# Perceiver attention, two layers of triangular-solve attention, and a mixture of experts

A Trainium2 kernel in raw Bass, and a series of changes to it. Each change is traced through the code, then its result is given.

The kernel runs a perceiver stage, then two layers of a linear attention whose 32-row triangular systems are solved on chip, then a routed expert stage. In the middle part, the tensor, scalar, Pool and vector engines all walk the one list `STEPS`, handling the two groups `u` of a pair at every step. Each pair goes through `prep` (norm, projections, keys), `solve` (gram matrices, level-by-level solve, output) and `out` (output projection and gated feed-forward). Banks 0 to 3 serve `prep` and `out` as `b0` and `b1`, banks 4 to 7 serve `solve`, and buffers such as `yn[u]`, `act_g[u]`, `ss[u]` and `rstd[u]` are reused by every pair. Hand-written semaphores with counts that grow by pair and group order the engines.

## The inputs

The reference program's inputs, by name, type and shape:

~~~text
x: float32 [64, 32, 128]
ctx_1024: float32 [64, 257, 128]
L0_xattn_w1: float32 [128, 512]
L0_xattn_b1: float32 [512]
L0_xattn_w2: float32 [512, 128]
L0_xattn_b2: float32 [128]
L0_xattn_g1: float32 [128]
L0_xattn_beta1: float32 [128]
L0_xattn_g2: float32 [128]
L0_xattn_beta2: float32 [128]
L0_xattn_g3: float32 [128]
L0_xattn_beta3: float32 [128]
L0_attn_Wq: float32 [2, 128, 128]
L0_attn_Wk: float32 [2, 128, 128]
L0_attn_Wv: float32 [2, 128, 128]
L0_attn_Wb: float32 [2, 128, 8]
L0_attn_Wo: float32 [2, 128, 128]
L0_attn_onorm_w: float32 [2, 16]
L0_attn_norm1_w: float32 [2, 128]
L0_attn_norm2_w: float32 [2, 128]
L0_attn_Wg: float32 [2, 128, 704]
L0_attn_Wd: float32 [2, 352, 128]
L0_attn_final_norm_w: float32 [128]
L0_ffn_gate_w: float32 [32, 128]
L0_ffn_gate_bias: float32 [32]
L0_ffn_w_gate: float32 [32, 64, 128]
L0_ffn_w_up: float32 [32, 64, 128]
L0_ffn_w_down: float32 [32, 128, 64]
L0_ffn_sh_gate: float32 [128, 128]
L0_ffn_sh_up: float32 [128, 128]
L0_ffn_sh_down: float32 [128, 128]
~~~

## The kernel

This version passes the check below. Parts that the changes do not touch are left out, as marked.

~~~python
from contextlib import ExitStack
import concourse.bass as bass
from concourse import mybir
F32 = mybir.dt.float32
I32 = mybir.dt.int32
BF16 = mybir.dt.bfloat16
ALU = mybir.AluOpType
ACT = mybir.ActivationFunctionType
AX = mybir.AxisListType
P = 128
D = 128
NJ = 16
GT = 4
GW = GT * D
NU = 2
IT = NJ // (GT * NU)
NA, S = 4, 32
KEYS = 257
FFC = 4
L = 2
H, DK = 8, 16
NG = NJ // GT
B32 = 32
NB = GT * H
SYS = NB * B32
LEVELS = (2, 4, 8, 16)
QKVB = 3 * D + H
INTER = 352
IC = [(0, 128), (128, 128), (256, 96)]
E = 32
EI = 64
NPAIR = E // 2
NGRP = 8
TOPG = 4
SCALE_ATT = float(D) ** -0.5
EPS_LN, EPS_RMS = 1e-5, 1e-6
NEG = -1e30
RSQRT_MAGIC = float(0x5F3759DF)
REPLACED = -3e38
ROUTE_SCALE = 2.5
# ... lines 41 to 43 left out
class Steps:
    def __init__(self, eng, sem):
        self.eng, self.sem, self.n = eng, sem, 0
    def counted(self, ins):
        ins.then_inc(self.sem, 1)
        self.n += 1
        return self.n
    def reached(self, n):
        self.eng.wait_ge(self.sem, n)
    def after(self, ins):
        self.reached(self.counted(ins))
    def end(self):
        self.eng.sem_clear(self.sem)
def need(eng, sem, it, k, per=NU):
    eng.wait_ge(sem, it * per + (k + 1))
def schedule():
    def prep(l, pr):
        kinds = (["ln"] if l == 0 else []) + ["n1", "tr", "pj0", "pj1", "sq", "rs", "kq", "kt0", "kt1"]
        return [(k, l, pr) for k in kinds]
    def solve(l, pr):
        kinds = ["gram0", "gram1", "gram2", "gram3", "xt"]
        for lv in range(len(LEVELS)):
            kinds += [f"y{lv}", f"z{lv}"]
        return [(k, l, pr) for k in kinds + ["u0", "w", "u1", "o", "onorm"]]
    def out(l, pr):
        kinds = ["otr", "wo", "n2", "mtr", "gu0", "gu1", "gu2", "down"] + (["fin"] if l == L - 1 else [])
        return [(k, l, pr) for k in kinds]
    steps = []
    for l in range(L):
        for pr in range(2):
            steps += prep(l, pr) + solve(l, pr) + out(l, pr)
    return steps
STEPS = schedule()
def perceiver(nc, x, ctx_t, ctx_z, ctx_last, rows, cols, w1, w2, wqkvb, wo, wgu, wd, gate_t, gate_bias,
              we_gate, we_up, we_down, sh_gate, sh_up, sh_down, ident_in, causal_in, spread_in, before_in, out):
    with ExitStack() as stack:
        def sb(name, shape, dt=F32):
            return stack.enter_context(nc.sbuf_tensor(name, shape, dt))
        def sem(name):
            return stack.enter_context(nc.semaphore(name))
        psum = stack.enter_context(nc.psum_tensor("psum", [P, 8 * 512], F32))
        banks = [psum[:, i * 512:(i + 1) * 512] for i in range(8)]
        ident = sb("ident", [P, P])
        causal = sb("causal", [P, S])
        spread = sb("spread", [96, NPAIR * P], BF16)
        before = sb("before", [P, NGRP * NGRP])
        rowv = sb("rowv", [P, 8, D])
# ... lines 91 to 104 left out
        XA = sb("XA", [P, NJ * D])
        x_mid = nc.dram_tensor("x_mid", (P, NJ * D), F32, kind="Internal").ap()
        X = sb("X", [P, NJ * D])
        R = sb("R", [P, NJ * D])
        zlast = sb("zlast", [P, NJ * D])
        NRING = 8
# ... lines 111 to 114 left out
        y = [yr[u][:, 0:GT, :] for u in range(NU)]
        yn = [sb(f"yn{u}", [P, GT, D]) for u in range(NU)]
        r = [yr[u][:, GT:2 * GT, :] for u in range(NU)]
        yT = [sb(f"yT{u}", [P, GW]) for u in range(NU)]
# ... lines 119 to 133 left out
        NT = NU * GT
# ... lines 135 to 146 left out
        def carve(flat):
            at = [0]
            def take(shape, parts=P, dt=F32):
# ... lines 150 to 155 left out
                if dt is not F32:
                    piece = piece.bitcast(dt)
                if len(shape) == 1:
                    return piece
                names = "abc"[:len(shape)]
                return piece.rearrange(f"p ({' '.join(names)}) -> p {' '.join(names)}",
                                       **{k: v for k, v in zip(names, shape)})
            return take
        take = carve(arena[:, :])
        BQ = [take((2 * GW,)) for g in range(NG)]
        KT = [[take((GW,)) for par in range(2)] for g in range(NG)]
        VB = [take((GW,)) for g in range(NG)]
        TT = [take((SYS,)) for k in range(NU)]
        NL = [take((SYS,)) for k in range(NU)]
        BD = [take((SYS,)) for k in range(NU)]
        XX = BQ
        OFF = [mid[:, k * 2 * SYS:(k + 1) * 2 * SYS] for k in range(NU)]
        YS = [zlast[:, k * GW:(k + 1) * GW] for k in range(NU)]
        UU = [zlast[:, (NU + k) * GW:(NU + k + 1) * GW] for k in range(NU)]
# ... lines 175 to 178 left out
        NH = GT * 2 * H
# ... lines 180 to 194 left out
        cmid = [take((GW,), E, BF16) for u in range(NU)]
        act_g = [act_o[:, u * GW:(u + 1) * GW] for u in range(NU)]
        scrap = [sb(f"scrap{u}", [P, 1]) for u in range(NU)]
        scrap2 = [sb(f"scrap2{u}", [P, 1]) for u in range(NU)]
        act_gu = [hT[u][:, 0, :] for u in range(NU)]
        act_a = [hT[u][:, 1, :] for u in range(NU)]
        x_in, const_in, zlast_in, w_in = sem("x_in"), sem("const_in"), sem("zlast_in"), sem("w_in")
        ring_in = [sem(f"ring_in{i}") for i in range(NRING)]
        consts_made, gb1s_made = sem("consts_made"), sem("gb1s_made")
        dve_steps, pool_steps = sem("dve_steps"), sem("pool_steps")
        a_var, a_rstd, a_norm, a_scaled = sem("a_var"), sem("a_rstd"), sem("a_norm"), sem("a_scaled")
        a_y, a_tr, a_yT = sem("a_y"), sem("a_tr"), sem("a_yT")
        sa_scores, sa_shift, sa_exp, sa_pT, sa_out = (sem("sa_scores"), sem("sa_shift"), sem("sa_exp"),
                                                      sem("sa_pT"), sem("sa_out"))
        ca_scores, ca_max, ca_exp, ca_tr, ca_pT, ca_out = (sem("ca_scores"), sem("ca_max"), sem("ca_exp"),
                                                           sem("ca_tr"), sem("ca_pT"), sem("ca_out"))
        ff_up, ff_h, ff_out, ff_res = sem("ff_up"), sem("ff_h"), sem("ff_out"), sem("ff_res")
        x_fin, x_done, x_out, x_home, masks_made, d_steps = sem("x_fin"), sem("x_done"), sem("x_out"), sem("x_home"), sem("masks_made"), sem("d_steps")
        d_var, d_rstd = sem("d_var"), sem("d_rstd")
        (q_r, q_ss, q_rr, q_h, q_tr, q_hT, q_proj, q_silu, q_sq, q_beta, q_vb, q_k, q_kb, k_tr, k_qtr, k_btr, k_kt, k_bq,
         k_bk) = map(sem, (
             "q_r", "q_ss", "q_rr", "q_h", "q_tr", "q_hT", "q_proj", "q_silu", "q_sq", "q_beta", "q_vb", "q_k", "q_kb",
             "k_tr", "k_qtr", "k_btr", "k_kt", "k_bq", "k_bk"))
        def slots(name):
            return [sem(f"{name}_{k}") for k in range(NU)]
        (g_mm, g_diag, g_off, s_eye, s_x, s_ymm, s_y, s_zmm, s_u0mm, s_u0, s_wmm, s_v1, s_u1mm, s_u1, s_omm, s_osq) = map(
            slots, ("g_mm", "g_diag", "g_off", "s_eye", "s_x", "s_ymm", "s_y", "s_zmm", "s_u0mm", "s_u0", "s_wmm",
                    "s_v1", "s_u1mm", "s_u1", "s_omm", "s_osq"))
        (o_n, o_tr, o_oT, o_wo, r1_ready, m_ss, m_rr, m_h, m_tr, m_hT, m_gu, m_silu, m_a, m_out, r2_ready, f_ss,
         f_rr) = map(sem, (
             "o_n", "o_tr", "o_oT", "o_wo", "r1_ready", "m_ss", "m_rr", "m_h", "m_tr", "m_hT", "m_gu", "m_silu", "m_a",
             "m_out", "r2_ready", "f_ss", "f_rr"))
        e_var, e_rstd, e_h, e_tr, e_hT, e_log, e_sig, e_comb, e_ctr, e_c3, e_mid, e_cf = (
            sem("e_var"), sem("e_rstd"), sem("e_h"), sem("e_tr"), sem("e_hT"), sem("e_log"), sem("e_sig"),
            sem("e_comb"), sem("e_ctr"), sem("e_c3"), sem("e_mid"), sem("e_cf"))
        x_gate, x_silu, x_gu, x_a, x_down = sem("x_gate"), sem("x_silu"), sem("x_gu"), sem("x_a"), sem("x_down")
        e_acc, e_otr, e_xo = sem("e_acc"), sem("e_otr"), sem("e_xo")
        out_done = [sem(f"out_done{u}") for u in range(NU)]
        consts = [(ident, ident_in), (causal, causal_in), (before, before_in),
                  (colv, cols)]
        N_CONST = 16 * (len(consts) + 1 + 1)
# ... lines 236 to 238 left out
        N_WEIGHT = 16 * (len(weights) + len(shared))
        def whole(t):
            if isinstance(t, bass.AP):
                return t
            return t[:, :] if len(t.shape) == 2 else t[:, :, :] if len(t.shape) == 3 else t[:, :, :, :]
        def tile_of(t, it, u, jj):
            return t[:, bass.ds(it * (NU * GW) + (u * GW + jj * D), D)]
        def group_of(t, it, u):
            return t[:, bass.ds(it * (NU * GW) + u * GW, GW)]
        def bc(ap, shape):
            return ap.to_broadcast(shape)
        def gcols(t, g):
            return t[:, g * GW:(g + 1) * GW]
        def even_blocks(t, s):
            return t.rearrange("p (b t s) -> p b t s", t=2, s=s)[:, :, 0, :]
        def system(n):
            half, hp, t2, par = n // 16, n // 4 % 4, n // 2 % 2, n % 2
            return half * 2 + t2, hp * 2 + par
        def head_cols(n):
            t, h = system(n)
            return slice(t * D + h * DK, t * D + (h + 1) * DK)
        block = stack.enter_context(nc.Block())
        @block.sync
        def _(sp):
# ... lines 263 to 267 left out
            def load_ctx(half):
                for n in range(NRING):
                    if half > 0:
                        sp.wait_ge(ca_out, (half - 1) * NT + n + 1)
                    sp.dma_start(zt_ring[:, n, :], ctx_t[half * NRING + n]).then_inc(ring_in[n], 16)
                    sp.dma_start(z_ring[:, n, :], ctx_z[half * NRING + n]).then_inc(ring_in[n], 16)
# ... lines 274 to 283 left out
            for it in range(IT):
                sp.wait_ge(x_done, (it + 1) * NU)
                half = slice(it * NU * GW, (it + 1) * NU * GW)
                sp.dma_start(x_mid[:, half], XA[:, half]).then_inc(x_out, 16)
            sp.wait_ge(x_out, 16 * IT)
            for a in range(NA):
                tb, t0 = a // 2, 16 * (a % 2)
                for s2 in range(2):
                    p0 = tb * 64 + s2 * B32 + t0
                    sp.dma_start(X[p0:p0 + NJ, :].rearrange("j (t d) -> j t d", d=D),
                                 x_mid[a * S + s2:(a + 1) * S:2, :].rearrange("t (j d) -> j t d", d=D)).then_inc(x_home, 16)
            for it in range(IT):
                for u in range(NU):
# ... lines 297 to 308 left out
        def _(pe):
            def transposes(bank, src, u, ready):
                for jj in range(GT):
                    last = pe.transpose(bank[:, jj * D:(jj + 1) * D], src[u][:, jj, :], ident[:, :])
                last.then_inc(ready, 1)
# ... lines 314 to 338 left out
                def scores(n):
                    u, jj = divmod(n, GT)
                    need(pe, a_yT, it, NU + u, per=3 * NU)
                    pe.wait_ge(ring_in[n], 32 * it + 32)
                    for a in range(NA):
                        last = pe.matmul(banks[n % 2][a * S:a * S + S, 0:KEYS],
                                         yT[u][:, jj * D + a * S:jj * D + a * S + S],
                                         zt_ring[:, n, a * KEYS:(a + 1) * KEYS], start=True, stop=True)
                    last.then_inc(ca_scores, 1)
                def turn(n):
                    need(pe, ca_exp, it, n, per=NT)
                    for c in range(2):
                        last = pe.transpose(banks[2 + n % 2][:, c * P:(c + 1) * P], pc[:, n, c * P:(c + 1) * P],
                                            ident[:, :])
                    last.then_inc(ca_tr, 1)
                def attend(n):
                    u, jj = divmod(n, GT)
                    need(pe, ca_pT, it, n, per=NT)
                    for a in range(NA):
                        for c in range(2):
                            last = pe.matmul(banks[4 + u][a * S:a * S + S, jj * D:(jj + 1) * D],
                                             pcT[:, n, c * P + a * S:c * P + a * S + S],
                                             z_ring[:, n, (c * NA + a) * D:(c * NA + a + 1) * D],
                                             start=(c == 0), stop=(c == 1))
                    last.then_inc(ca_out, 1)
# ... lines 364 to 388 left out
            def solve_y(k, lv, g):
                s = LEVELS[lv]
                for n in range(NB):
                    for c in range(4):
                        rows_ = slice(c * B32, (c + 1) * B32)
                        sys_ = slice(n * B32, (n + 1) * B32)
                        last = pe.matmul(
                            banks[4 + 2 * k][rows_, n * DK:(n + 1) * DK].rearrange("p (b s) -> p b s", s=s),
                            NL[k][rows_, sys_], even_blocks(XX[g][rows_, sys_], s), start=True, stop=True)
                return last
            def solve_z(k):
                for n in range(NB):
                    for c in range(4):
                        rows_ = slice(c * B32, (c + 1) * B32)
                        last = pe.matmul(banks[5 + 2 * k][rows_, n * DK:(n + 1) * DK],
                                         TT[k][rows_, n * B32:(n + 1) * B32],
                                         YS[k][rows_, n * DK:(n + 1) * DK], start=True, stop=True)
                return last
            def gram(k, g, q):
                half, hpp = divmod(q, 2)
                for m in range(4):
                    t, par = half * 2 + m // 2, m % 2
                    for c in range(4):
                        tb, s2 = divmod(c, 2)
                        for hh in range(2):
                            rows_ = slice((hpp * 2 + hh) * B32, (hpp * 2 + hh + 1) * B32)
                            width = (2 - tb) * 2 * B32
                            q0 = ((t * 2 + s2) * 2 + tb) * 2 * B32
                            last = pe.matmul(
                                banks[4 + 2 * k + hh][c * B32:(c + 1) * B32, m * D:m * D + width],
                                KT[g][par][rows_, t * D + c * B32:t * D + (c + 1) * B32],
                                BQ[g][rows_, q0:q0 + width], start=True, stop=True)
                return last
            def blocks(bank, lhs, rhs, pairs_, fresh=None):
                for n in range(NB):
                    for c, (row, col) in enumerate(pairs_):
                        first = True if fresh is None else fresh and n == 0
                        last = pe.matmul(bank[col * B32:(col + 1) * B32, head_cols(n)],
                                         lhs[row * B32:(row + 1) * B32, n], rhs[row * B32:(row + 1) * B32, head_cols(n)],
                                         start=first, stop=True, skip_group_check=fresh is not None)
                return last
            def by_pair(bank, jj):
                return bank[:, jj * D:(jj + 1) * D].rearrange("p (s b q) -> p b s q", s=2, b=2)
            def of_systems(t):
                return t.rearrange("p (n q) -> p n q", q=B32)
            for kind, l, pr in STEPS:
                pi = l * 2 + pr
                for u in range(NU):
                    g = pr * NU + u
                    i = l * NG + g
                    b0, b1 = banks[2 * u], banks[2 * u + 1]
                    s0, s1_ = banks[4 + 2 * u], banks[5 + 2 * u]
                    if kind == "tr":
                        pe.wait_ge(q_h, i + 1)
                        if i >= NU:
                            pe.wait_ge(k_bk, i - NU + 1)
                        transposes(b0, yn, u, q_tr)
                    elif kind in ("pj0", "pj1"):
                        part = int(kind[2])
# ... lines 448 to 451 left out
                        for jj in range(2):
                            col = (part * 2 + jj) * D
                            last = pe.matmul((b0, b1)[jj][:, 0:QKVB], yT[u][:, col:col + D], wqkvb_sb[:, l, :],
                                             start=True, stop=True)
                        last.then_inc(q_proj, 1)
                    elif kind == "kt0":
                        pe.wait_ge(q_k, i + 1)
                        for jj in range(GT):
                            last = pe.transpose(b0[:, jj * D:(jj + 1) * D], qkv[u][:, jj, D:2 * D], ident[:, :])
                        last.then_inc(k_tr, 1)
                        for jj in range(GT):
                            last = pe.transpose(by_pair(b1, jj), qkv[u][:, jj, 0:D], ident[:, :])
                        last.then_inc(k_qtr, 1)
                    elif kind == "kt1":
                        pe.wait_ge(q_kb, i + 1)
                        pe.wait_ge(k_kt, i + 1)
                        for jj in range(GT):
                            last = pe.transpose(by_pair(b0, jj), act_g[u][:, jj * D:(jj + 1) * D], ident[:, :])
                        last.then_inc(k_btr, 1)
                    elif kind[:4] == "gram":
                        q = int(kind[4])
                        if q == 0:
                            pe.wait_ge(k_bk, i + 1)
                            if i >= NU:
                                pe.wait_ge(o_n, i - NU + 1)
                        else:
                            pe.wait_ge(g_off[u], pi * 4 + q)
                        gram(u, g, q).then_inc(g_mm[u], 1)
                    elif kind[0] == "y":
                        lv = int(kind[1])
                        pe.wait_ge(s_x[u], pi * 5 + lv + 1)
                        if lv == 0:
                            pe.wait_ge(g_off[u], pi * 4 + 4)
                        solve_y(u, lv, g).then_inc(s_ymm[u], 1)
                    elif kind[0] == "z":
                        lv = int(kind[1])
                        pe.wait_ge(s_y[u], pi * 4 + lv + 1)
                        solve_z(u).then_inc(s_zmm[u], 1)
                    elif kind == "u0":
                        pe.wait_ge(s_x[u], pi * 5 + 5)
                        pe.wait_ge(q_vb, i + 1)
                        blocks(s0, of_systems(TT[u]), VB[g], ((0, 0), (1, 1))).then_inc(s_u0mm[u], 1)
                    elif kind == "w":
                        pe.wait_ge(s_u0[u], pi + 1)
                        off = OFF[u].rearrange("p (n c q) -> p n c q", c=2, q=B32)
                        blocks(s0, off[:, :, 1, :], UU[u], ((0, 2), (1, 3)), fresh=True)
                        blocks(s1_, off[:, :, 0, :], UU[u], ((0, 2), (1, 3))).then_inc(s_wmm[u], 1)
                        blocks(s0, of_systems(BD[u]), UU[u], ((0, 0), (1, 1)))
                    elif kind == "u1":
                        pe.wait_ge(s_v1[u], pi + 1)
                        for n in range(NB):
                            for c in (2, 3):
                                rows_ = slice(c * B32, (c + 1) * B32)
                                last = pe.matmul(s1_[rows_, head_cols(n)], TT[u][rows_, n * B32:(n + 1) * B32],
                                                 YS[u][rows_, head_cols(n)], start=True, stop=True)
                        last.then_inc(s_u1mm[u], 1)
                    elif kind == "o":
                        pe.wait_ge(s_u1[u], pi + 1)
                        blocks(s0, of_systems(BD[u]), UU[u], ((2, 2), (3, 3)), fresh=False).then_inc(s_omm[u], 1)
                    elif kind == "otr":
                        pe.wait_ge(o_n, i + 1)
                        pe.wait_ge(k_bk, i + 1)
                        if i >= NU:
                            pe.wait_ge(r2_ready, i - NU + 1)
                        transposes(b0, yn, u, o_tr)
                    elif kind == "wo":
                        pe.wait_ge(o_oT, i + 1)
                        for jj in range(GT):
                            last = pe.matmul(b1[:, jj * D:(jj + 1) * D], yT[u][:, jj * D:(jj + 1) * D], wo_sb[:, l, :],
                                             start=True, stop=True)
                        last.then_inc(o_wo, 1)
                    elif kind == "mtr":
                        pe.wait_ge(m_h, i + 1)
                        transposes(b0, yn, u, m_tr)
                    elif kind[:2] == "gu":
                        c = int(kind[2])
                        f0, fn = IC[c]
                        if c == 0:
                            pe.wait_ge(m_hT, i + 1)
                        else:
                            pe.wait_ge(m_silu, 3 * pi * NU + (c - 1) * NU + u + 1)
                        pe.matmul(b0[0:fn, :], wgu_sb[:, l, f0:f0 + fn], yT[u][:, :], start=True, stop=True)
                        if c > 0:
                            pe.wait_ge(m_a, 3 * pi * NU + (c - 1) * NU + u + 1)
                        pe.matmul(b1[0:fn, :], wgu_sb[:, l, INTER + f0:INTER + f0 + fn], yT[u][:, :],
                                  start=True, stop=True).then_inc(m_gu, 1)
                    elif kind == "down":
                        pe.wait_ge(m_a, 3 * pi * NU + 2 * NU + u + 1)
                        for jj in range(GT):
                            for c, (f0, fn) in enumerate(IC):
                                last = pe.matmul(b0[:, jj * D:(jj + 1) * D], hm[u][0:fn, c, jj * D:(jj + 1) * D],
                                                 wd_sb[0:fn, l, c, :], start=(c == 0), stop=(c == 2))
                        last.then_inc(m_out, 1)
            with pe.Fori(0, IT) as it:
                for u in range(NU):
                    need(pe, e_h, it, u)
                    transposes(banks[4 * u], yn, u, e_tr)
                for u in range(NU):
                    need(pe, e_hT, it, u)
# ... lines 551 to 554 left out
                def gate_up(p, u):
                    n = (p + 1) * NU + u
                    if n >= NU:
                        need(pe, x_a, it, n - NU, per=(NPAIR + 1) * NU)
                    w = p % (NPAIR + 1)
                    pe.matmul(banks[4 * u][:, :], weg_sb[:, w, :], yT[u][:, :], start=True, stop=True)
                    last = pe.matmul(banks[4 * u + 1][:, :], weu_sb[:, w, :], yT[u][:, :], start=True, stop=True)
                    if p >= 0:
                        last = pe.matmul(banks[4 * u + 2][:, :], spread[:, p * P:(p + 1) * P], c3[u][:, :],
                                         start=True, stop=True)
                    last.then_inc(x_gate, 1)
                def down(p, u):
                    n = (p + 1) * NU + u
                    need(pe, x_a, it, n, per=(NPAIR + 1) * NU)
                    pe.matmul(banks[4 * u + 3][:, :], wed_sb[:, p % (NPAIR + 1), :], act_a[u][:, :],
                              start=(p == -1), stop=(p == NPAIR - 1), skip_group_check=True).then_inc(x_down, 1)
# ... lines 571 to 589 left out
                for u in range(NU):
                    need(pe, e_acc, it, u)
                    for jj in range(GT):
                        last = pe.transpose(banks[4 * u][:, jj * D:(jj + 1) * D], r[u][:, jj, :], ident[:, :])
                    last.then_inc(e_otr, 1)
        @block.scalar
        def _(act):
            def copy(out_, in_, scale=1.0):
                return act.activation(out_, in_, ACT.Copy, scale=scale)
# ... lines 599 to 625 left out
            def squares(src, u, done):
                for jj in range(GT):
                    last = act.activation(act_g[u][:, jj * D:(jj + 1) * D], src[:, jj * D:(jj + 1) * D], ACT.Square,
                                          scale=float(D) ** -0.5, accum_out=ss[u][:, jj:jj + 1])
                last.then_inc(done, 1)
            act.wait_ge(masks_made, 1)
            for kind, l, pr in STEPS:
                pi = l * 2 + pr
                for u in range(NU):
                    g = pr * NU + u
                    i = l * NG + g
                    b0, b1 = banks[2 * u], banks[2 * u + 1]
                    s0, s1_ = banks[4 + 2 * u], banks[5 + 2 * u]
                    if kind == "n1":
                        if l == 0:
                            act.wait_ge(q_r, i + 1)
                        else:
                            act.wait_ge(r2_ready, i - NG + 1)
                            act.wait_ge(m_a, 3 * NU * (2 + pr))
                            if pr > 0:
                                act.wait_ge(x_fin, NU)
                        squares(gcols(R, g), u, q_ss)
                    elif kind == "tr":
                        act.wait_ge(q_tr, i + 1)
                        copy(yT[u][:, :], b0, colv[:, C_N1 + l:C_N1 + l + 1]).then_inc(q_hT, 1)
                    elif kind in ("pj0", "pj1"):
                        part = int(kind[2])
                        act.wait_ge(q_proj, pi * 4 + part * 2 + u + 1)
                        if part == 0 and i >= NU:
                            act.wait_ge(q_vb, i - NU + 1)
                        both = psum[:, 2 * u * 512:(2 * u + 2) * 512].rearrange("p (j c) -> p j c", j=2)
                        act.activation(qkv[u][:, part * 2:part * 2 + 2, :], both[:, :, 0:3 * D], ACT.Silu)
                        act.activation(th[u][:, part * 2:part * 2 + 2, :], both[:, :, 3 * D:QKVB], ACT.Tanh,
                                       scale=0.5).then_inc(q_silu, 1)
                    elif kind == "sq":
                        act.wait_ge(q_silu, pi * 4 + 2 + u + 1)
                        act.activation(sq[u].rearrange("p (j c) -> p j c", j=GT), qkv[u][:, :, 0:2 * D],
                                       ACT.Square).then_inc(q_sq, 1)
                    elif kind == "kt0":
                        act.wait_ge(k_tr, i + 1)
                        for par in range(2):
                            last = copy(KT[g][par], b0, head_of[par])
                        last.then_inc(k_kt, 1)
                        act.wait_ge(k_qtr, i + 1)
                        copy(BQ[g].rearrange("p (n c q) -> p n c q", c=2, q=B32)[:, :, 1, :],
                             b1.rearrange("p (n q) -> p n q", q=B32)).then_inc(k_bq, 1)
                    elif kind == "kt1":
                        act.wait_ge(k_btr, i + 1)
                        copy(BQ[g].rearrange("p (n c q) -> p n c q", c=2, q=B32)[:, :, 0, :],
                             b0.rearrange("p (n q) -> p n q", q=B32)).then_inc(k_bk, 1)
                    elif kind[:4] == "gram":
                        q = int(kind[4])
                        if q == 0:
                            copy(TT[u].rearrange("p (n q) -> p n q", q=B32),
                                 bc(eye32.unsqueeze(1), [P, NB, B32])).then_inc(s_eye[u], 1)
                        act.wait_ge(g_diag[u], pi * 4 + q + 1)
                        n0 = q * 8
                        copy(OFF[u][0:64, n0 * 64:(n0 + 8) * 64].rearrange("p (n c) -> p n c", c=64),
# ... lines 684 to 697 left out
                    elif kind == "otr":
                        act.wait_ge(o_tr, i + 1)
                        copy(yT[u][:, :], b0, colv[:, C_ON + l:C_ON + l + 1]).then_inc(o_oT, 1)
                    elif kind == "n2":
                        act.wait_ge(r1_ready, i + 1)
                        squares(gcols(R, g), u, m_ss)
                    elif kind == "mtr":
                        act.wait_ge(m_tr, i + 1)
                        copy(yT[u][:, :], b0, colv[:, C_N2 + l:C_N2 + l + 1]).then_inc(m_hT, 1)
                    elif kind[:2] == "gu":
                        c = int(kind[2])
                        fn = IC[c][1]
                        act.wait_ge(m_gu, 3 * pi * NU + c * NU + u + 1)
                        if c > 0:
                            act.wait_ge(m_a, 3 * pi * NU + (c - 1) * NU + u + 1)
                        act.activation(act_g[u][0:fn, :], b0[0:fn, :], ACT.Silu).then_inc(m_silu, 1)
                    elif kind == "fin":
                        act.wait_ge(r2_ready, i + 1)
# ... lines 716 to 718 left out
            with act.Fori(0, IT) as it:
# ... lines 720 to 726 left out
                for u in range(NU):
                    need(act, x_gate, it, u, per=(NPAIR + 1) * NU)
                    act.activation(act_g[u][:, :], banks[4 * u][:, :], ACT.Silu).then_inc(x_silu, 1)
                for u in range(NU):
                    need(act, e_ctr, it, u)
# ... lines 732 to 735 left out
                for p in range(NPAIR):
                    for u in range(NU):
# ... lines 738 to 741 left out
                        if p > 0:
                            need(act, x_gu, it, n - 2 * NU, per=NPAIR * NU)
                        act.activation(act_g[u][:, :], banks[4 * u][:, :], ACT.Silu).then_inc(x_silu, 1)
                for u in range(NU):
                    need(act, x_down, it, NPAIR * NU + u, per=(NPAIR + 1) * NU)
# ... lines 747 to 749 left out
        def _(pool):
# ... lines 751 to 755 left out
            def rsqrt(st, u, src, n, eps, done):
                v = ve[u][:, 0:n]
                st.after(pool.tensor_tensor(v, src, eps[:, 0:n], ALU.add))
                pool.tensor_tensor(rstd[u][:, 0:n], v, neg_half[:, 0:n], ALU.pow).then_inc(done, 1)
            def affine(u, g, b, st, done):
                g_ = bc(rowv[:, g:g + 1, :], [P, GT, D])
                b_ = bc(rowv[:, b:b + 1, :], [P, GT, D])
                st.after(pool.tensor_tensor(r[u][:, :, :], yn[u][:, :, :], g_, ALU.mult))
                pool.tensor_tensor(y[u][:, :, :], r[u][:, :, :], b_, ALU.add).then_inc(done, 1)
# ... lines 765 to 787 left out
            for kind, l, pr in STEPS:
                for u in range(NU):
# ... lines 790 to 806 left out
                    elif kind == "fin":
                        pool.wait_ge(f_ss, i - NG + 1)
                        rsqrt(st, u, ss[u][:, 0:GT], GT, eps_rms, f_rr)
            st.end()
# ... lines 811 to 817 left out
        def _(dve):
            def stats(st, src, u, done):
                for jj in range(GT):
                    last = dve.bn_stats(stat[u][:, jj, :], src(jj))
                st.after(last)
                for jj in range(GT):
                    last = dve.bn_aggr(mv[u][:, jj, :], stat[u][:, jj, :])
                last.then_inc(done, 1)
            def normed(src, dst, u):
                for jj in range(GT):
                    last = dve.tensor_scalar(dst(jj), src(jj), mv[u][:, jj, 0:1], rstd[u][:, jj:jj + 1],
                                             ALU.subtract, ALU.mult)
                return last
            def rms_scaled(dst, src, u):
                return dve.tensor_tensor(dst, src.rearrange("p (j c) -> p j c", j=GT),
                                         bc(rstd[u][:, 0:GT].unsqueeze(2), [P, GT, D]), ALU.mult)
            def head_rsqrt(st, n):
                v, g, w = hve[:, 0:n], hrs[:, 0:n], hsum[:, 0:n]
                st.after(dve.tensor_scalar(v, w, EPS_RMS, None, ALU.add))
                st.after(dve.tensor_scalar(g.bitcast(I32), v.bitcast(I32), -0.5, RSQRT_MAGIC, ALU.mult, ALU.add))
                for _ in range(3):
                    st.after(dve.tensor_tensor(w, g, v, ALU.mult))
                    st.after(dve.scalar_tensor_tensor(out=w, in0=w, scalar=-0.5, in1=g, op0=ALU.mult, op1=ALU.mult))
                    st.after(dve.scalar_tensor_tensor(out=g, in0=w, scalar=1.5, in1=g, op0=ALU.add, op1=ALU.mult))
            dve.wait_ge(x_in, 16)
            dve.wait_ge(const_in, N_CONST)
            with dve.Fori(0, IT) as it:
                st = Steps(dve, dve_steps)
                X_ = [lambda jj, u=u: tile_of(XA, it, u, jj) for u in range(NU)]
# ... lines 847 to 878 left out
                def row_max(n):
                    need(dve, ca_scores, it, n, per=NT)
                    dve.tensor_reduce(nmax[:, n:n + 1], banks[n % 2][:, 0:KEYS], AX.X, ALU.max,
                                      negate=True).then_inc(ca_max, 1)
                def keep_turned(n):
                    need(dve, ca_tr, it, n, per=NT)
                    dve.tensor_copy(pcT[:, n, :], banks[2 + n % 2][:, 0:2 * P]).then_inc(ca_pT, 1)
# ... lines 886 to 929 left out
                for u in range(NU):
                    need(dve, a_scaled, it, 2 * NU + u, per=3 * NU)
                    st.reached(done[u])
                    dve.tensor_tensor(group_of(XA, it, u), group_of(XA, it, u),
                                      yn[u][:, :, :].rearrange("p j c -> p (j c)"), ALU.add).then_inc(x_done, 1)
                st.end()
            st = Steps(dve, d_steps)
# ... lines 937 to 941 left out
            for n, s in enumerate(LEVELS):
                st.after(dve.tensor_reduce(hsum[:, 0:B32 // 2 // s],
                                           eye32.rearrange("p (b t s) -> p b t s", t=2, s=s)[:, :, 1, :], AX.X, ALU.add))
                st.after(dve.tensor_copy(lower[n].rearrange("p (b s) -> p b s", s=s),
                                         bc(hsum[:, 0:B32 // 2 // s].unsqueeze(2), [P, B32 // 2 // s, s])))
            dve.tensor_tensor(causal1, strict, eye32, ALU.add).then_inc(masks_made, 1)
            dve.wait_ge(masks_made, 1)
            dve.wait_ge(x_home, 16 * 2 * NA)
            for kind, l, pr in STEPS:
                pi = l * 2 + pr
# ... lines 952 to 961 left out
                for u in range(NU):
# ... lines 963 to 966 left out
                    if kind == "ln":
                        stats(st, lambda jj: gcols(X, g)[:, jj * D:(jj + 1) * D], u, d_var)
                        dve.wait_ge(d_rstd, i + 1)
                        normed(lambda jj: gcols(X, g)[:, jj * D:(jj + 1) * D],
                               lambda jj: gcols(R, g)[:, jj * D:(jj + 1) * D], u).then_inc(q_r, 1)
                    elif kind == "n1":
                        dve.wait_ge(q_rr, i + 1)
                        if l == 0:
                            dve.wait_ge(q_r, i + 1)
                        rms_scaled(yn[u][:, :, :], gcols(R, g), u).then_inc(q_h, 1)
                    elif kind == "sq":
                        dve.wait_ge(q_silu, pi * 4 + 2 + u + 1)
# ... lines 979 to 991 left out
                    elif kind[:4] == "gram":
# ... lines 993 to 995 left out
                        mine = slice(q * 8 * B32, (q + 1) * 8 * B32)
                        for c, (dst, mask) in enumerate(((NL[u], strict), (BD[u], causal1))):
                            last = dve.tensor_tensor(dst[:, mine].rearrange("p (n q) -> p n q", q=B32), four[:, :, c, :],
                                                     bc(mask.unsqueeze(1), [P, 8, B32]), ALU.mult)
                        last.then_inc(g_diag[u], 1)
                    elif kind == "xt":
                        dve.wait_ge(s_eye[u], pi + 1)
                        dve.wait_ge(g_diag[u], pi * 4 + 4)
                        odd = [t[u].rearrange("p (n b t) -> p n b t", b=B32 // 2, t=2)[:, :, :, 1] for t in (TT, NL)]
                        st.after(dve.copy_predicated(odd[0], bc(pairs.bitcast(I32).unsqueeze(1), [P, NB, B32 // 2]),
# ... lines 1006 to 1020 left out
                    elif kind == "onorm":
                        dve.tensor_tensor(yn[u][:, :, :].rearrange("p j (h e) -> p (j h) e", e=DK),
                                          s0.rearrange("p (h e) -> p h e", e=DK),
                                          bc(hrs[:, u * NB:(u + 1) * NB].unsqueeze(2), [P, NB, DK]),
                                          ALU.mult).then_inc(o_n, 1)
                    elif kind == "wo":
                        dve.wait_ge(o_wo, i + 1)
                        dve.tensor_tensor(gcols(R, g), b1, gcols(R, g), ALU.add).then_inc(r1_ready, 1)
                    elif kind == "n2":
                        dve.wait_ge(m_rr, i + 1)
                        rms_scaled(yn[u][:, :, :], gcols(R, g), u).then_inc(m_h, 1)
                    elif kind[:2] == "gu":
                        c = int(kind[2])
                        fn = IC[c][1]
                        dve.wait_ge(m_silu, 3 * pi * NU + c * NU + u + 1)
                        dve.tensor_tensor(hm[u][0:fn, c, :], b1[0:fn, :], act_g[u][0:fn, :], ALU.mult).then_inc(m_a, 1)
                    elif kind == "down":
                        dve.wait_ge(m_out, i + 1)
                        dve.tensor_tensor(gcols(R, g), b0, gcols(R, g), ALU.add).then_inc(r2_ready, 1)
                    elif kind == "fin":
                        dve.wait_ge(f_rr, i - NG + 1)
                        st.after(rms_scaled(yn[u][:, :, :], gcols(R, g), u))
                        st.after(dve.tensor_tensor(yn[u][:, :, :], yn[u][:, :, :],
                                                   bc(rowv[:, FINALW:FINALW + 1, :], [P, GT, D]), ALU.mult))
                        dve.tensor_tensor(gcols(X, g), gcols(X, g), yn[u][:, :, :].rearrange("p j c -> p (j c)"),
                                          ALU.add).then_inc(x_fin, 1)
                        dve.wait_ge(x_fin, i - NG + 1)
            with dve.Fori(0, IT) as it:
                X_ = [lambda jj, u=u: tile_of(X, it, u, jj) for u in range(NU)]
                yn_ = [lambda jj, u=u: yn[u][:, jj, :] for u in range(NU)]
                st = Steps(dve, dve_steps)
                for u in range(NU):
                    stats(st, X_[u], u, e_var)
                for u in range(NU):
                    need(dve, e_rstd, it, u)
                    normed(X_[u], yn_[u], u).then_inc(e_h, 1)
                need(dve, e_sig, it, NU - 1)
                tt = dve.tensor_tensor
                st.after(tt(sc[:, :, :], sg[:, :, :], bc(gbias[:, :].unsqueeze(1), [P, NT, E]), ALU.add))
                pair = sc[:, :, :].rearrange("p j (g c k) -> p (j g) c k", g=NGRP, c=2)
                tt(pmx[:, :, :], pair[:, :, :, 0], pair[:, :, :, 1], ALU.max)
                st.after(tt(pmn[:, :, :], pair[:, :, :, 0], pair[:, :, :, 1], ALU.min))
                tt(gs[:, 0, :], pmx[:, :, 0], pmx[:, :, 1], ALU.max)
                tt(gs[:, 1, :], pmx[:, :, 0], pmx[:, :, 1], ALU.min)
                st.after(tt(gs[:, 2, :], pmn[:, :, 0], pmn[:, :, 1], ALU.max))
                st.after(tt(gs[:, 3, :], gs[:, 1, :], gs[:, 2, :], ALU.max))
# ... lines 1067 to 1082 left out
                for u in range(NU):
                    need(dve, x_silu, it, u, per=(NPAIR + 1) * NU)
                    dve.tensor_tensor(act_a[u][:, :], banks[4 * u + 1][:, :], act_g[u][:, :],
                                      ALU.mult).then_inc(x_a, 1)
                st.after(dve.tensor_scalar(msk[:, :, :], msk[:, :, :], 0.0, None, ALU.add))
# ... lines 1088 to 1125 left out
    def tr(w):
        return np.ascontiguousarray(w.T)
    def chunks(w, n):
        return w.reshape(n, P, -1).transpose(1, 0, 2)
# ... lines 1130 to 1170 left out
_ORDER = ["x", "ctx_t", "ctx_z", "ctx_last", "rows", "cols", "w1", "w2", "wqkvb", "wo", "wgu", "wd", "gate_t",
          "gate_bias", "we_gate", "we_up", "we_down", "sh_gate", "sh_up", "sh_down", "ident", "causal", "spread",
          "before"]
def kernel(**inputs):
# ... lines 1175 to 1181 left out
    for name in _ORDER:
        arr = laid[name]
        arrays[f"in_{name}"] = arr
        args.append(nc.dram_tensor(f"in_{name}", arr.shape, _mybir.dt.from_np(arr.dtype), kind="ExternalInput").ap())
    args.append(nc.dram_tensor("out_0", (P, NJ * D), _mybir.dt.float32, kind="ExternalOutput").ap())
# ... lines 1187 to 1191 left out
~~~

## The check

Each version is built for the chip and then run in the instruction-level simulator with its race detector on. The run must end, and the outputs must be finite and agree with the reference within bounds. A version can fail by a data race (a PSUM bank conflict among them), a semaphore race, a deadlock, NaN or inf, wrong values, a read of memory that it has not written, or a refusal by the build. The simulator fills memory that was never written with NaN and refuses most reads of bytes that still belong to an earlier tile.

## Change 1, to the kernel above

~~~diff
--- before.py
+++ after.py
@@ -56,6 +56,15 @@
         self.eng.sem_clear(self.sem)
 def need(eng, sem, it, k, per=NU):
     eng.wait_ge(sem, it * per + (k + 1))
+def merge(main, side):
+    steps, put = [], 0
+    for n, step in enumerate(main):
+        steps.append(step)
+        upto = len(side) * (n + 1) // (len(main) - 3)
+        while put < min(upto, len(side)):
+            steps.append(side[put])
+            put += 1
+    return steps
 def schedule():
     def prep(l, pr):
         kinds = (["ln"] if l == 0 else []) + ["n1", "tr", "pj0", "pj1", "sq", "rs", "kq", "kt0", "kt1"]
@@ -68,11 +77,12 @@
     def out(l, pr):
         kinds = ["otr", "wo", "n2", "mtr", "gu0", "gu1", "gu2", "down"] + (["fin"] if l == L - 1 else [])
         return [(k, l, pr) for k in kinds]
-    steps = []
-    for l in range(L):
-        for pr in range(2):
-            steps += prep(l, pr) + solve(l, pr) + out(l, pr)
-    return steps
+    steps = prep(0, 0)
+    steps += merge(solve(0, 0), prep(0, 1))
+    steps += merge(solve(0, 1), out(0, 0) + prep(1, 0))
+    steps += merge(solve(1, 0), out(0, 1) + prep(1, 1))
+    steps += merge(solve(1, 1), out(1, 0))
+    return steps + out(1, 1)
 STEPS = schedule()
 def perceiver(nc, x, ctx_t, ctx_z, ctx_last, rows, cols, w1, w2, wqkvb, wo, wgu, wd, gate_t, gate_bias,
               we_gate, we_up, we_down, sh_gate, sh_up, sh_down, ident_in, causal_in, spread_in, before_in, out):
@@ -209,7 +219,7 @@
         ca_scores, ca_max, ca_exp, ca_tr, ca_pT, ca_out = (sem("ca_scores"), sem("ca_max"), sem("ca_exp"),
                                                            sem("ca_tr"), sem("ca_pT"), sem("ca_out"))
         ff_up, ff_h, ff_out, ff_res = sem("ff_up"), sem("ff_h"), sem("ff_out"), sem("ff_res")
-        x_fin, x_done, x_out, x_home, masks_made, d_steps = sem("x_fin"), sem("x_done"), sem("x_out"), sem("x_home"), sem("masks_made"), sem("d_steps")
+        x_done, x_out, x_home, masks_made, d_steps = sem("x_done"), sem("x_out"), sem("x_home"), sem("masks_made"), sem("d_steps")
         d_var, d_rstd = sem("d_var"), sem("d_rstd")
         (q_r, q_ss, q_rr, q_h, q_tr, q_hT, q_proj, q_silu, q_sq, q_beta, q_vb, q_k, q_kb, k_tr, k_qtr, k_btr, k_kt, k_bq,
          k_bk) = map(sem, (
@@ -475,12 +485,14 @@
                             if i >= NU:
                                 pe.wait_ge(o_n, i - NU + 1)
                         else:
+                            pe.wait_ge(g_diag[u], pi * 4 + q)
                             pe.wait_ge(g_off[u], pi * 4 + q)
                         gram(u, g, q).then_inc(g_mm[u], 1)
                     elif kind[0] == "y":
                         lv = int(kind[1])
                         pe.wait_ge(s_x[u], pi * 5 + lv + 1)
                         if lv == 0:
+                            pe.wait_ge(g_diag[u], pi * 4 + 4)
                             pe.wait_ge(g_off[u], pi * 4 + 4)
                         solve_y(u, lv, g).then_inc(s_ymm[u], 1)
                     elif kind[0] == "z":
@@ -510,7 +522,7 @@
                         blocks(s0, of_systems(BD[u]), UU[u], ((2, 2), (3, 3)), fresh=False).then_inc(s_omm[u], 1)
                     elif kind == "otr":
                         pe.wait_ge(o_n, i + 1)
-                        pe.wait_ge(k_bk, i + 1)
+                        pe.wait_ge(k_bk, min(i + NU + 1, L * NG))
                         if i >= NU:
                             pe.wait_ge(r2_ready, i - NU + 1)
                         transposes(b0, yn, u, o_tr)
@@ -641,9 +653,6 @@
                             act.wait_ge(q_r, i + 1)
                         else:
                             act.wait_ge(r2_ready, i - NG + 1)
-                            act.wait_ge(m_a, 3 * NU * (2 + pr))
-                            if pr > 0:
-                                act.wait_ge(x_fin, NU)
                         squares(gcols(R, g), u, q_ss)
                     elif kind == "tr":
                         act.wait_ge(q_tr, i + 1)
@@ -1042,9 +1051,8 @@
                         st.after(rms_scaled(yn[u][:, :, :], gcols(R, g), u))
                         st.after(dve.tensor_tensor(yn[u][:, :, :], yn[u][:, :, :],
                                                    bc(rowv[:, FINALW:FINALW + 1, :], [P, GT, D]), ALU.mult))
-                        dve.tensor_tensor(gcols(X, g), gcols(X, g), yn[u][:, :, :].rearrange("p j c -> p (j c)"),
-                                          ALU.add).then_inc(x_fin, 1)
-                        dve.wait_ge(x_fin, i - NG + 1)
+                        st.after(dve.tensor_tensor(gcols(X, g), gcols(X, g),
+                                                   yn[u][:, :, :].rearrange("p j c -> p (j c)"), ALU.add))
             with dve.Fori(0, IT) as it:
                 X_ = [lambda jj, u=u: tile_of(X, it, u, jj) for u in range(NU)]
                 yn_ = [lambda jj, u=u: yn[u][:, jj, :] for u in range(NU)]
~~~

The change interleaves each `solve` with other pairs' `prep` and `out` steps through `merge`, removes `x_fin` and two `n1` waits, and adds `g_diag` and later `k_bk` waits. Two things are to be checked: whether every reader of `yn[u]`, `act_g[u]` and `b0` finishes before the next writer in the merged order, and whether `r2_ready` alone orders the layer-1 `squares` in `n1` behind earlier readers.

`merge` divides by `len(main) - 3`, 15, so every side step stands behind main step `w` or earlier, and `onorm` comes after them all. For `yn[u]`, in the first three merges the vector engine passes `q_silu` at the side pair's `sq` before `onorm`, and that count needs the finished `tr`; in the last it passes `m_silu` at `gu2`, hence `mtr`. `n2` follows `o_wo`, hence `otr`; the next `n1` follows `m_silu`, hence `mtr`. For `act_g[u]`, the scalar engine awaits `k_btr` at `kt1` before the later `n2` squares. For `b0`, `otr` awaits `k_bk` at `i + 3`, the next pair's `kt1` copy, capped at 8; `tr` awaits `k_bk` at `i - 1` and `q_h`, which in layer 1 is given after the vector engine's `down`.

Layer-1 `n1` has `i` 4 to 7 and awaits `r2_ready` 1 to 4. The side lists `out(0, 0) + prep(1, 0)` and `out(0, 1) + prep(1, 1)` put `down` of the same groups just before it. The vector queue is strict FIFO, so that count includes both `gu2` products, and `m_rr` before them ends Pool's read of `ss[u]`. `fin` of the third pair comes only in the last merge, after every `n1`.

Verdict: it passes the check.

Result: the version passed the check.

## Change 2, on top of change 1

~~~diff
--- before.py
+++ after.py
@@ -485,14 +485,12 @@
                             if i >= NU:
                                 pe.wait_ge(o_n, i - NU + 1)
                         else:
-                            pe.wait_ge(g_diag[u], pi * 4 + q)
                             pe.wait_ge(g_off[u], pi * 4 + q)
                         gram(u, g, q).then_inc(g_mm[u], 1)
                     elif kind[0] == "y":
                         lv = int(kind[1])
                         pe.wait_ge(s_x[u], pi * 5 + lv + 1)
                         if lv == 0:
-                            pe.wait_ge(g_diag[u], pi * 4 + 4)
                             pe.wait_ge(g_off[u], pi * 4 + 4)
                         solve_y(u, lv, g).then_inc(s_ymm[u], 1)
                     elif kind[0] == "z":
@@ -522,7 +520,7 @@
                         blocks(s0, of_systems(BD[u]), UU[u], ((2, 2), (3, 3)), fresh=False).then_inc(s_omm[u], 1)
                     elif kind == "otr":
                         pe.wait_ge(o_n, i + 1)
-                        pe.wait_ge(k_bk, min(i + NU + 1, L * NG))
+                        pe.wait_ge(k_bk, i + 1)
                         if i >= NU:
                             pe.wait_ge(r2_ready, i - NU + 1)
                         transposes(b0, yn, u, o_tr)
~~~

The change removes the tensor engine's two `g_diag` waits in `gram` and `y0`, and lowers the `k_bk` count awaited in `otr` to `i + 1`. Two things are to be checked: whether `g_off[u]` at the awaited count implies that the `NL` and `BD` reads of the gram banks are done, and whether `otr` overwrites `b0` only after the next pair's `kt1` copy into `BQ` has read it.

At gram step `q` the scalar engine issues `act.wait_ge(g_diag[u], pi * 4 + q + 1)` before its `OFF` copies, which `g_off[u]` counts. The vector engine increments `g_diag[u]` on the last of the `NL` and `BD` products, its reads of the gram banks. Gram `q` awaits `g_off[u]` at `pi * 4 + q`; that needs scalar step `q - 1`, which passed `g_diag[u]` at `pi * 4 + q`. At `y0` the count `pi * 4 + 4` carries the same proof.

`otr` of pair 0 now awaits `k_bk` 1 and 2, while the copies of pair 1's `kt1` out of `b0` give 3 and 4. In the merge of `solve(0, 1)`, `gram0` is appended first and 17 * 1 // 15 = 1 side step, `otr`, follows. That `gram0` has `i` 2 and 3 and awaits `k_bk` 3 and 4 on the same queue. The next merge gives 5 and 6 likewise. In the last, 9 * 1 // 15 is 0, so `gram0`, awaiting 7 and 8, and `gram1` precede `otr`. Matmuls start in program order, as the Trainium skill's TensorE page states, so `b0` has been read.

Verdict: it passes the check.

Result: the version passed the check.

## Change 3, on top of change 1

~~~diff
--- before.py
+++ after.py
@@ -219,7 +219,7 @@
         ca_scores, ca_max, ca_exp, ca_tr, ca_pT, ca_out = (sem("ca_scores"), sem("ca_max"), sem("ca_exp"),
                                                            sem("ca_tr"), sem("ca_pT"), sem("ca_out"))
         ff_up, ff_h, ff_out, ff_res = sem("ff_up"), sem("ff_h"), sem("ff_out"), sem("ff_res")
-        x_done, x_out, x_home, masks_made, d_steps = sem("x_done"), sem("x_out"), sem("x_home"), sem("masks_made"), sem("d_steps")
+        x_fin, x_done, x_out, x_home, masks_made, d_steps = sem("x_fin"), sem("x_done"), sem("x_out"), sem("x_home"), sem("masks_made"), sem("d_steps")
         d_var, d_rstd = sem("d_var"), sem("d_rstd")
         (q_r, q_ss, q_rr, q_h, q_tr, q_hT, q_proj, q_silu, q_sq, q_beta, q_vb, q_k, q_kb, k_tr, k_qtr, k_btr, k_kt, k_bq,
          k_bk) = map(sem, (
@@ -485,14 +485,12 @@
                             if i >= NU:
                                 pe.wait_ge(o_n, i - NU + 1)
                         else:
-                            pe.wait_ge(g_diag[u], pi * 4 + q)
                             pe.wait_ge(g_off[u], pi * 4 + q)
                         gram(u, g, q).then_inc(g_mm[u], 1)
                     elif kind[0] == "y":
                         lv = int(kind[1])
                         pe.wait_ge(s_x[u], pi * 5 + lv + 1)
                         if lv == 0:
-                            pe.wait_ge(g_diag[u], pi * 4 + 4)
                             pe.wait_ge(g_off[u], pi * 4 + 4)
                         solve_y(u, lv, g).then_inc(s_ymm[u], 1)
                     elif kind[0] == "z":
~~~

The change removes the tensor engine's two `g_diag` waits in `gram` and `y0`, and allocates a semaphore `x_fin` that no instruction uses. Two things are to be checked: whether each awaited `g_off[u]` count implies that the vector engine has finished reading the gram banks for `NL` and `BD`, and whether the kernel's semaphores, with `x_fin` among them, fit the number available.

Gram results lie in `banks[4 + 2 * k + hh]`. The vector engine turns them into `NL[u]` and `BD[u]` and increments `g_diag[u]` on the second product; the scalar engine copies them to `OFF[u]`, counted by `g_off[u]`, only behind `act.wait_ge(g_diag[u], pi * 4 + q + 1)`. For pair 0, `gram1` awaits `g_off[u]` 1, so the scalar engine has passed `g_diag[u]` 1. For `y0` the awaited 4 stands behind `g_diag[u]` 4, and for pair 3 the awaited 16 stands behind 16. The merged side steps write `b0` and `b1`, banks 0 to 3, so no side step between two grams touches these banks.

The printed `sem` calls make 46 semaphores through `d_rstd` with `x_fin` counted, 19 for the `q_` and `k_` names, 32 from `slots`, 17 from `o_n` to `f_rr`, 20 from `e_var` to `e_xo`, and 2 for `out_done`: 136. The kernel above allocates the same 136, and the Trainium skill's overview page gives 256 per NeuronCore. Nothing awaits `x_fin`, so its staying at 0 blocks no engine.

Verdict: it passes the check.

Result: the version passed the check.

## Change 4, on top of change 2

~~~diff
--- before.py
+++ after.py
@@ -77,12 +77,11 @@
     def out(l, pr):
         kinds = ["otr", "wo", "n2", "mtr", "gu0", "gu1", "gu2", "down"] + (["fin"] if l == L - 1 else [])
         return [(k, l, pr) for k in kinds]
-    steps = prep(0, 0)
-    steps += merge(solve(0, 0), prep(0, 1))
-    steps += merge(solve(0, 1), out(0, 0) + prep(1, 0))
-    steps += merge(solve(1, 0), out(0, 1) + prep(1, 1))
-    steps += merge(solve(1, 1), out(1, 0))
-    return steps + out(1, 1)
+    steps = []
+    for l in range(L):
+        for pr in range(2):
+            steps += prep(l, pr) + solve(l, pr) + out(l, pr)
+    return steps
 STEPS = schedule()
 def perceiver(nc, x, ctx_t, ctx_z, ctx_last, rows, cols, w1, w2, wqkvb, wo, wgu, wd, gate_t, gate_bias,
               we_gate, we_up, we_down, sh_gate, sh_up, sh_down, ident_in, causal_in, spread_in, before_in, out):
~~~

The change returns `schedule` to running `prep`, `solve` and `out` of each pair in sequence, leaving `merge` uncalled and every wait as it stands. Two things are to be checked: whether layer-1 `squares` in `n1` write `act_g[u]` only after the preceding `gu2` product has read it, and whether `n1` of the last pair writes `ss[u]` only after `fin`'s `rsqrt` has read it.

In the sequential list, `n1` of layer 1's first pair comes after `down` of layer 0's second pair. For u = 0 it has `i` 4 and awaits `r2_ready` 1, which the very first pair's `down` gave long before. The last reader of `act_g[0]` is the vector engine's `gu2` product of the second pair, released by `m_silu` at 6 + 4 + 0 + 1 = 11.

The scalar engine's own newest wait on that engine is in `gu2` for u = 1: `m_a` at 6 + 2 + 1 + 1 = 10, the `gu1` products. The `gu2` product for u = 0 would be number 11. So after its second `gu2` Silu the scalar engine may start `squares` and write `act_g[0]` while that product still reads it. This is a data race, and on a chip it can spoil `hm[0]`.

`ss[u]` is a second fault. `n1` of the last pair awaits `r2_ready` 3 and 4, already reached, and no `f_rr`, so Pool's `rsqrt` in `fin` may still be reading `ss[u]`. That step lies a whole pair later in `STEPS`, so the `act_g[0]` write is met first.

Verdict: it fails with a data race.

Result: the version failed with a data race.

~~~text
RaceCondition: Single-core race (core 0)
WRITE(act_o) without proper synchronization with prior op READ(act_o) which is DVE instruction #547, but this WRITE is only synchronized with DVE instructions through #546.
Prior Instruction I-15724 : DVE TensorTensor wait:S[m_silu]>=11 out=[dt.float32@pc_set+1024:[[2056, 96], [1, 512]]] in=[dt.float32@psum_set+512:[[4096, 96], [1, 512]], dt.float32@act_o_set:[[1024, 96], [1, 512]]] op=AluOpType.mult  update:S[m_a]++1
Current Instruction I-14179 : ACT Activation wait:S[r2_ready]>=1 out=[dt.float32@act_o_set:[[1024, 128], [1, 128]], dt.float32@ss0_set:[[4, 128], [1, 1]]] in=[dt.float32@R_set:[[2048, 128], [1, 128]], 0, 0.08838834764831845, 0] func=ActivationFunctionType.Square 
~~~

## Change 5, to the kernel above

~~~diff
--- before.py
+++ after.py
@@ -466,7 +466,7 @@
                         pe.wait_ge(q_kb, i + 1)
                         pe.wait_ge(k_kt, i + 1)
                         for jj in range(GT):
-                            last = pe.transpose(by_pair(b0, jj), act_g[u][:, jj * D:(jj + 1) * D], ident[:, :])
+                            last = pe.transpose(b0[:, jj * D:(jj + 1) * D], act_g[u][:, jj * D:(jj + 1) * D], ident[:, :])
                         last.then_inc(k_btr, 1)
                     elif kind[:4] == "gram":
                         q = int(kind[4])
@@ -475,6 +475,7 @@
                             if i >= NU:
                                 pe.wait_ge(o_n, i - NU + 1)
                         else:
+                            pe.wait_ge(g_diag[u], pi * 4 + q)
                             pe.wait_ge(g_off[u], pi * 4 + q)
                         gram(u, g, q).then_inc(g_mm[u], 1)
                     elif kind[0] == "y":
~~~

The change makes `kt1` write its transposes to `b0` in plain column order instead of through `by_pair`, and adds a `g_diag` wait before the later `gram` steps. Two things are to be checked: whether both halves of `BQ[g]`, copied from `b0` and `b1`, hold the column order that `gram` assumes, and whether `g_diag[u]` can reach `pi * 4 + q` before gram `q` is issued.

`by_pair` views a 128-column group as `"p (s b q) -> p b s q"`, so a transposed column in order (b, s, q) lands at (s, b, q). `gram` relies on this: with `tb, s2 = divmod(c, 2)` it starts at `((t * 2 + s2) * 2 + tb) * 2 * B32`, block order 0, 2, 1, 3 in terms of `c`. `kt0` still writes `b1` through `by_pair`, and that fills the `c=1` half of `BQ[g]`. `kt1` now leaves `b0` in order 0, 1, 2, 3, and the scalar engine's copy into the `c=0` half keeps that order.

So in every group the two middle 32-column blocks of the `c=0` half are exchanged. For `c` = 1 (`tb` 0, `s2` 1), `gram` multiplies the `KT` columns of block 1 by the columns of block 2, and for `c` = 2 the reverse. `NL` takes that half under `strict`, so in those two blocks the solved systems mix columns of two blocks, finite but wrong.

The vector engine's step `q - 1` brings `g_diag[u]` to `pi * 4 + q`, and `g_off[u]` already lies behind it, so the added wait ends. The outputs disagree with the reference.

Verdict: it gives wrong values.

Result: the version gave wrong values.

~~~text
output 0 (64, 32, 128): relative error 1.002e+00 (under 2e-2 is asked for); farthest at (25, 7, 103): -30.98225212097168 for 20.90548324584961
~~~
